# A change to a kernel

A Trainium2 kernel in raw Bass. Each change is traced through the code before it is run; then its result is given, and at the end why.

## The inputs

The reference program's inputs, by name, type and shape:

~~~text
L0_attn_x: float32 [2, 1024, 128]
L0_attn_Wq: float32 [128, 128]
L0_attn_Wk: float32 [128, 128]
L0_attn_Wv: float32 [128, 128]
L0_attn_Wo: float32 [128, 128]
L0_attn_W_down_kv: float32 [128, 32]
L0_attn_W_up_k: float32 [32, 128]
L0_attn_W_up_v: float32 [32, 128]
L0_ffn_router_w: float32 [160, 128]
L0_ffn_expert_bias: float32 [160]
L0_ffn_w_gate: float32 [160, 64, 128]
L0_ffn_w_down: float32 [160, 128, 64]
L0_ffn_w_gate_shared: float32 [64, 128]
L0_ffn_w_down_shared: float32 [128, 64]
L1_attn_M_init: float32 [128, 128]
L1_attn_eta_w: float32 [128]
L1_attn_eta_b: float32 [1]
L1_attn_alpha_w: float32 [128]
L1_attn_alpha_b: float32 [1]
L1_attn_gate_w: float32 [128]
L1_attn_gate_b: float32 [1]
L1_attn_vg_w1: float32 [128, 128]
L1_attn_vg_w2: float32 [128, 128]
L1_ffn_gate_w: float32 [8, 128]
L1_ffn_w13_weight: float32 [8, 512, 128]
L1_ffn_w2_weight: float32 [8, 128, 256]
~~~

## The kernel

This version passes the check below. Parts that the changes do not touch are left out, as marked.

~~~python
from contextlib import ExitStack
import concourse.bass as bass
import numpy as np
from concourse import mybir
F32 = mybir.dt.float32
BF16 = mybir.dt.bfloat16
F32R = mybir.dt.float32r
I32 = mybir.dt.int32
ALU = mybir.AluOpType
ACT = mybir.ActivationFunctionType
AX = mybir.AxisListType
P = 128
B, S, D = 2, 1024, 128
T = B * S
NT = T // P
G = 4
GW = T // G
TPG = NT // G
H, HD = 16, 8
NH = B * H
QT = S // P
LAT = 32
PAIRS = 9
CLAMP = 10000.0
DECAY = 0.01 * 0.01
SCALE = 1.0 / (float(np.sqrt(np.float32(D))) + 1e-8)
# ... lines 27 to 38 left out
RING = 8
BOUND = 40.0
TW = 2 * S - P
CREDIT = 2
class Link:
    def __init__(self, eng, sem):
        self.eng, self.sem, self.n, self.turn = eng, sem, 0, 0
    def sign(self, ins):
        ins.then_inc(self.sem, 1)
        self.n += 1
        return ins
    def wait(self):
        self.eng.wait_ge(self.sem, self.n + self.turn)
    def __call__(self, ins):
        self.sign(ins)
        self.wait()
        return ins
    def end_loop(self, turns, per_turn):
        self.n, self.turn = self.n + (turns - 1) * per_turn, 0
def build(nc, a, out):
    with ExitStack() as ctx:
        def sb(name, shape, dt=F32):
            return ctx.enter_context(nc.sbuf_tensor(name, shape, dt))
        def sem(name):
            return ctx.enter_context(nc.semaphore(name))
        def dram(name, shape, dt):
            return nc.dram_tensor(name, shape, dt, kind="Internal").ap()
# ... lines 66 to 70 left out
        def bank(n):
            return wide[n // 2][:, (n % 2) * 512:(n % 2) * 512 + 512]
        x = sb("x", [P, NT, D])
        xn = sb("xn", [P, NT, D])
        xnT = sb("xnT", [P, T])
# ... lines 76 to 78 left out
        ident = sb("ident", [P, P])
        half = sb("half", [P, NT])
        wq = sb("wq", [P, D])
        wk = sb("wk", [P, D])
        wv = sb("wv", [P, D])
        wo = sb("wo", [P, D])
# ... lines 85 to 93 stand in the diff
        v_flat = v_heads[:, :, :, :].rearrange("p n t d -> p (n t d)")
        o_heads = sb("o_heads", [P, QT, NH + 1, HD])
        q_stack = [[sb(f"q_stack{s}{u}", [P, S], BF16) for u in range(2)] for s in range(2)]
# ... lines 97 to 111 stand in the diff
        minus_bound = sb("minus_bound", [P, 1])
        evac = [sb(f"evac{u}", [P, GW]) for u in range(2)]
        o_sum = [sb(f"o_sum{u}", [P, QT // 2, 2, HD + 1]) for u in range(2)]
# ... lines 115 to 133 left out
        xl = sb("xl", [P, T], F32R)
        raw_pairs = (3, 2)
# ... lines 136 to 141 stand in the diff
            return [w_parts[:, u * 4 * D + (2 + k) * D:u * 4 * D + (3 + k) * D] for k in range(2)]
        def ffn_parts(u, j):
# ... lines 144 to 146 left out
        hh = [sb(f"hh{u}", [P, GW], F32R) for u in range(2)]
        hl = [sb(f"hl{u}", [P, GW], F32R) for u in range(2)]
# ... lines 149 to 155 left out
        ones = sb("ones", [P, P])
# ... lines 157 to 174 left out
        m_norm = sb("m_norm", [P, 4, B])
        out_sum = [sb(f"out_sum{b}", [P, CH]) for b in range(B)]
        memT = big[:, 3 * T:4 * T]
        def across(ap, n):
            return bass.AP(ap.tensor, ap.offset, [list(ap.ap[0]), [0, n]])
# ... lines 180 to 188 left out
        taken = choice(24, 8)
        marked = choice(32, 16)
# ... lines 191 to 198 stand in the diff
        w2_dram = dram("w_ffn_parts", [FT_N, P, 6 * D], F32)
        x_loaded = sem("x_loaded")
        w_loaded = sem("w_loaded")
        consts = sem("consts")
        table = sem("table")
# ... lines 204 to 208 left out
        xn_ready = sem("xn_ready")
        xnT_psum = sem("xnT_psum")
# ... lines 211 to 234 stand in the diff
        bound_root = sem("bound_root")
        flag_ready = sem("flag_ready")
        first_half = sem("first_half")
        whole = sem("whole")
        corner_done = sem("corner_done")
        exp_done = sem("exp_done")
        pv_done = sem("pv_done")
        v_loaded = sem("v_loaded")
# ... lines 243 to 250 stand in the diff
        exp_ready = sem("exp_ready")
        prT_psum = sem("prT_psum")
        prT_ready = sem("prT_ready")
        o_psum = sem("o_psum")
# ... lines 255 to 343 left out
            return t.rearrange("b (t p) d -> p (b t) d", p=P)
        def ready(eng, s, n):
            eng.wait_ge(s, n + (1 + CREDIT))
        def free(eng, s, n, buffers=2):
            eng.wait_ge(s, n + (1 + CREDIT - buffers))
        def logits1(g):
            return wide[2 + g % 2][:].rearrange("p (b e) -> p b e", b=2)[:, :, 0:2 * NE]
        block = ctx.enter_context(nc.Block())
        @block.sync
        def _(sp):
# ... lines 354 to 362 left out
            sp.dma_start(b_pair[:], bass.AP(a["b_tok"].tensor, 0, [[1, 2], [1, 1]])).then_inc(w2_loaded, 16)
            sp.dma_start(b_tok[:], bass.AP(a["b_tok"].tensor, 0, [[0, P], [1, 3]])).then_inc(w2_loaded, 16)
# ... lines 365 to 368 left out
            def load_raw(i, u):
                n, w = raw_pairs[u], a["w_exp"]
                sp.dma_start(w_raw[u][:, 0:n * 2 * D].rearrange("p (m n) -> p m n", m=n),
                             w[bass.ds(i * 5 + 3 * u, n), :, :].rearrange("m p n -> p m n")).then_inc(raw_loaded[u], 16)
# ... lines 373 to 375 left out
            def save_parts(i, u):
# ... lines 377 to 380 left out
                if u == 1:
                    sp.dma_start(w2_dram[bass.ds(i, 1), :, :].rearrange("m p n -> p (m n)"), xl[:, 8 * D:14 * D].bitcast(F32))\
                        .then_inc(w_saved[1], 16)
            for u in range(2):
# ... lines 385 to 414 stand in the diff
                for u in range(2):
                    ready(sp, scores_done, i * (2 * QT) + ((u + 1) * QT - 1))
                    load_stacks(i * 2 + (2 + u), u)
# ... lines 418 to 426 stand in the diff
                save_parts(NH // 2 - 1, u)
            def load_pair(m, u):
                sp.dma_start(w_parts[:, u * 4 * D:u * 4 * D + 2 * D].bitcast(F32), w_dram[bass.ds(m, 1), :, 0:2 * D].rearrange("m p n -> p (m n)"))\
# ... lines 430 to 436 left out
            def load_rows(m, u):
                sp.dma_start(cb[u], bass.AP(c_dram.tensor, m * (2 * T), [[0, EI], [T, 2], [1, T]])).then_inc(cb_loaded[u], 16)
# ... lines 439 to 446 left out
            for g in range(G):
                cols = slice(g * GW, (g + 1) * GW)
# ... lines 449 to 483 left out
        def _(pool):
            link = Link(pool, pool_link)
# ... lines 486 to 497 stand in the diff
                    pool.wait_ge(var_ready, G * k + g + 1)
# ... lines 499 to 532 stand in the diff
            pool.wait_ge(v_ready, G)
            fast = pool.value_load(flag[0:1, 0:1], min_val=0, max_val=1)
            def take_values(n, u):
                pool.tensor_copy(v_cur[u][:, :, 0:HD], v_flat[:, bass.ds(n * (QT * HD), QT * HD)].rearrange("p (t d) -> p t d", t=QT))\
                    .then_inc(v_loaded, 1)
            def spread_ones(m):
                return bass.AP(ones[:].tensor, ones[:].offset, [list(ones[:].ap[0]), [0, m], [0, 2], [0, EI]])
            def split_chunk(i, u):
                n = raw_pairs[u]
                raw = w_raw[u][:, 0:n * 2 * D].rearrange("p (m k e i) -> p m k e i", m=n, k=2, e=2)
                gate = staged[u][:, 0:n * 4 * D].rearrange("p (m k i e) -> p m k e i", m=n, k=4, e=2)
                down = staged[u][:, 0:n * 4 * D].rearrange("p (m k e i) -> p m k e i", m=n, k=4, e=2)
                pool.wait_ge(raw_loaded[u], i * (16 * (u + 1)) + 16 * (u + 1))
                pool.wait_ge(w_saved[u], i * (16 * (u + 1)) + 16)
                link.sign(pool.tensor_tensor(gate[:, :, 0, :, :], raw[:, :, 0, :, :], spread_ones(n), ALU.mult))
                link.sign(pool.tensor_tensor(down[:, :, 2, :, :], raw[:, :, 1, :, :], spread_ones(n), ALU.mult))
                if u == 1:
                    link.sign(pool.tensor_tensor(xl[:, 8 * D:11 * D], w_raw[1][:, 4 * D:7 * D], across(ones[:, 0:1], 3 * D), ALU.mult))
                link.wait()
                pool.tensor_tensor(gate[:, :, 1, :, :], raw[:, :, 0, :, :], gate[:, :, 0, :, :].bitcast(F32), ALU.subtract)
                ins = pool.tensor_tensor(down[:, :, 3, :, :], raw[:, :, 1, :, :], down[:, :, 2, :, :].bitcast(F32), ALU.subtract)
                if u == 1:
                    ins = pool.tensor_tensor(xl[:, 11 * D:14 * D], w_raw[1][:, 4 * D:7 * D], xl[:, 8 * D:11 * D].bitcast(F32), ALU.subtract)
                ins.then_inc(w_split, 1)
# ... lines 557 to 577 stand in the diff
            link.sign(pool.memset(hid[0], 0.0))
            link(pool.memset(hid[1], 0.0))
            pool.sem_inc(moe_zero, 1)
# ... lines 581 to 584 left out
            link.wait()
            pool.sem_inc(halves_zero, 1)
# ... lines 587 to 595 left out
            link.wait()
            pool.sem_inc(ffn_zero, 1)
# ... lines 598 to 604 left out
            for n in range(NCH):
                pool.wait_ge(norm_sq, n + 1)
                pool.tensor_tensor(m_norm[:, 2, :], m_norm[:, 1, :], root[:, 0:B], ALU.pow).then_inc(norm_ready, 1)
            norm(3)
# ... lines 609 to 620 stand in the diff
                    act.wait_ge(xnT_psum, n + 1)
                    cols = slice(g * GW, (g + 1) * GW)
                    if k == 1 and g == 0:
                        act.wait_ge(w_saved[0], 16 + NH // 2 * 16)
                    if k % 2:
                        act.activation(xh[:, cols], bank(n % 2), ACT.Copy)
                    act.activation(xnT[:, cols], bank(n % 2), ACT.Copy).then_inc(xnT_ready, 1)
                    if k == 2 and g:
                        token_gates(g - 1)
                if k == 2:
                    token_gates(G - 1)
# ... lines 632 to 677 stand in the diff
                act.sem_inc(exp_done, CREDIT)
                with act.Fori(0, NH // 2) as i:
                    for c in range(2 * QT):
                        n = i * (2 * QT) + c
                        ready(act, corner_done, n)
                        ready(act, whole, n)
                        act.wait_ge(pv_done, n + 1)
# ... lines 685 to 690 stand in the diff
                    for c in range(2 * QT + 1):
                        if c < 2 * QT:
# ... lines 693 to 696 left out
                            act.activation(pr[c % 2], sc[c % 2], ACT.Exp, bias=row[:, c % 2, 1:2],
                                           accum_out=row[:, c % 2, 2:3]).then_inc(exp_ready, 1)
                        if c >= 1:
# ... lines 700 to 702 left out
                            act.activation(prT[(c - 1) % 2], wide[2][:], ACT.Copy).then_inc(prT_ready, 1)
            for g in range(G):
                act.wait_ge(oT_psum, g + 1)
                act.activation(oT[:, g * GW:(g + 1) * GW], bank(g % 2), ACT.Copy).then_inc(oT_ready, 1)
# ... lines 707 to 718 left out
            for g in range(G):
                cols = slice(g * GW, (g + 1) * GW)
# ... lines 721 to 752 left out
            for n in range(NCH):
                act.wait_ge(scale_ready, n + 1)
                for b in range(B):
                    act.wait_ge(mz_psum[b], n + 1)
                    act.activation(silu_z[b][:], bank(b)[:, 0:CH], ACT.Silu, scale=m_norm[:, 3, b:b + 1],
                                   accum_out=h_sum[b][:]).then_inc(mz_silu[b], 1)
# ... lines 759 to 786 left out
        def _(pe):
            pe.wait_ge(consts, 1)
            def norm(k, read_group=None):
                for g in range(G):
                    n = G * k + g
                    pe.wait_ge(xn_ready, n + 1)
                    if g >= 2:
                        pe.wait_ge(xnT_ready, n - 1)
                    for t in range(TPG):
                        ins = pe.transpose(bank(n % 2)[:, t * P:(t + 1) * P], xn[:, g * TPG + t, :], ident[:])
                    ins.then_inc(xnT_psum, 1)
                    if read_group and g:
                        read_group(g - 1)
                if read_group:
                    read_group(G - 1)
# ... lines 802 to 845 stand in the diff
            pe.matmul(bank(4)[:, 0:1], ones[0:1, :], bound[0:1, 1:2], start=True, stop=True).then_inc(bound_psum, 1)
            pe.wait_ge(stacks_zero, 1)
            pe.wait_ge(flag_ready, 1)
            fast = pe.value_load(flag[0:1, 0:1], min_val=0, max_val=1)
            with pe.If(fast == 1):
                pe.sem_inc(first_half, CREDIT)
                pe.sem_inc(whole, CREDIT)
                pe.sem_inc(pv_done, RING)
                pe.sem_inc(evacT_psum, CREDIT)
                def scores(i, c):
                    n, u, k = i * (2 * QT) + c, c // QT % 2, c % QT
# ... lines 857 to 863 stand in the diff
                            ins = pe.matmul(wide[c % 2][:, lo:mid], k_stack[0][u][:, keys], q_stack[1][u][:, lo:mid],
# ... lines 865 to 868 left out
                        ins.then_inc((first_half, whole)[j], 1)
                def products(i, c):
# ... lines 871 to 875 left out
                    for done_step in (c - 1, c):
                        at_ring = done_step % RING * S
                        for h in range(2):
                            at = 32 * (2 * (done_step % 2) + h)
# ... lines 880 to 883 left out
                def turn(n, u, half_):
# ... lines 885 to 906 left out
            with pe.Else():
                pe.sem_inc(s_psum, CREDIT)
                pe.sem_inc(prT_psum, CREDIT)
                pe.sem_inc(o_psum, CREDIT)
                with pe.Fori(0, NH // 2) as i:
                    for c in range(2 * QT + 2):
# ... lines 913 to 919 stand in the diff
                                                k_stack[1][u][:, k * 512:(k + 1) * 512], start=True, stop=True)
# ... lines 921 to 1120 left out
            with pe.Fori(0, FT_N // CB) as i:
                for c in range(turn_):
                    n, u, g = i * turn_ + c, c // G, c % G
                    cols = slice(g * GW, (g + 1) * GW)
# ... lines 1125 to 1143 left out
        def _(dve):
            link = Link(dve, dve_link)
            def norm(k):
                for g in range(G + 1):
# ... lines 1148 to 1162 left out
                    if g >= 1:
# ... lines 1164 to 1169 left out
                        link.wait()
# ... lines 1171 to 1174 left out
            def low_x(k, g):
                cols = slice(g * GW, (g + 1) * GW)
                dve.wait_ge(xnT_ready, G * k + g + 1)
# ... lines 1178 to 1235 stand in the diff
                def diagonal_tile(i, c):
                    n, k = i * (2 * QT) + c, c % QT
                    ready(dve, first_half, n)
                    tile = wide[c % 2][:, k * P:(k + 1) * P]
                    dve.tensor_tensor(tile, tile, corner[:], ALU.mult).then_inc(corner_done, 1)
                def evacuate(i, c):
                    u = c // QT
                    n = i * 2 + u
                    dve.wait_ge(pv_done, i * (2 * QT) + (c + RING))
                    free(dve, evacT_psum, n)
                    dve.tensor_copy(evac[1 - u][:], bank(4 + 1 - u)).then_inc(evac_ready, 1)
# ... lines 1247 to 1283 left out
                evacuate(NH // 2, 0)
                for part in range(3):
                    finish(NH, 0, part)
# ... lines 1287 to 1293 stand in the diff
                with dve.Fori(0, NH // 2) as i:
                    per_turn = 2 * QT * 4
                    slink.turn = i * per_turn
                    for c in range(2 * QT + 2):
                        if c < 2 * QT:
                            n, q = i * (2 * QT) + c, c % QT
                            at = S - P - q * P
                            ready(dve, s_psum, n)
                            free(dve, exp_ready, n)
                            dve.tensor_tensor(sc[c % 2], wide[c % 2][:], unfold[:, at:at + S], ALU.mult).then_inc(s_clamped, 1)
# ... lines 1304 to 1307 left out
                            dve.tensor_scalar(row[:, c % 2, 1:2], row[:, c % 2, 0:1], -1.0, None, ALU.mult).then_inc(max_ready, 1)
# ... lines 1309 to 1536 left out
~~~

## The check

Each version is built for the chip and then run in the instruction-level simulator with its race detector on. The run must end, and the outputs must be finite and agree with the reference within bounds. A version can fail by a data race, a semaphore race, a deadlock, NaN or inf, wrong values, a read of memory that it has not written, or a refusal by the build. The simulator fills memory that was never written with NaN and refuses most reads of bytes that still belong to an earlier tile. The race detector takes semaphore waits and drains, with what follows from them, as order. Queue order serves between TensorE's matmuls and transposes, except in the row-tile case below; on another engine it does not order a compute instruction's write after an earlier compute instruction's read, whatever the distance. It also counts as data races, when nothing orders them, two engines on one PSUM bank and 32-partition quadrant, reads included; two matmuls from different row tiles of one tiling mode into one bank and quadrant; and two Pool instructions in which different Q7 cores both read or both write the same 16 partitions, the cores being counted from each operand's start partition. A wait on an engine's compute instruction covers its earlier compute instructions. Most reads of SBUF or PSUM bytes last written under another tensor's name are refused, padding included.

## Change 1, to the kernel above

~~~diff
--- before.py
+++ after.py
@@ -85,9 +85,13 @@
         w_down = sb("w_down", [P, LAT])
         w_up = sb("w_up", [LAT, 2 * D])
         big = sb("big", [P, 4 * T])
-        kvT = big[:, 0:512]
-        latT = big[0:LAT, 512:1024]
-        qk_f = [big[:, 1024 + u * 1024:2048 + u * 1024].rearrange("p (w t) -> p w t", w=2) for u in range(2)]
+        w_T = big[:, 2 * S:2 * S + P]
+        a_T = big[0:LAT, 2 * S + P:2 * S + 2 * P]
+        a_up = big[:, 2 * S + 2 * P:2 * S + 4 * P]
+        late_f = big[:, 2 * S + 4 * P:3 * S]
+        diagonal = big[:, 4736:4736 + P].bitcast(I32)
+        near = big[:, 4736 + P:4736 + 2 * P]
+        ratio = big[:, 4736 + 2 * P:4736 + 3 * P]
         distance = big[:, 5120:5120 + TW].bitcast(I32)
         time = big[:, 7104:7104 + S].bitcast(I32)
         v_heads = sb("v_heads", [P, NH, QT, HD])
@@ -97,15 +101,20 @@
         k_stack = [[sb(f"k_stack{s}{u}", [P, S], BF16) for u in range(2)] for s in range(2)]
         v_cur = [sb(f"v_cur{u}", [P, QT, 32]) for u in range(2)]
         ring = sb("ring", [P, RING * S])
-        parts = [t.bitcast(BF16).rearrange("p (s i t) -> p s i t", s=4, i=3) for t in (ring[:, 0:3 * S], big[:, 5 * S:8 * S])]
-        qk_sq = ring[:, 3 * S:4 * S].rearrange("p (w t) -> p w t", w=2)
-        folded = ring[:, 4 * S:6 * S].rearrange("p (s t) -> p s t", s=4)
+        parts = [ring[:, u * 3 * S:(u + 1) * 3 * S].bitcast(BF16).rearrange("p (s i t) -> p s i t", s=4, i=3) for u in range(2)]
+        qk_f = [t.rearrange("p (w t) -> p w t", w=2)
+                for t in (ring[:, 6 * S:7 * S], ring[:, 7 * S:8 * S], big[:, 0:S], big[:, S:2 * S])]
+        late_size = 3 * GW // 2
+        late_parts = [xn[:, :, :].rearrange("p t d -> p (t d)")[:, k * late_size:(k + 1) * late_size] for k in range(2)]
+        late_parts += [big[:, 5 * S + k * late_size:5 * S + (k + 1) * late_size] for k in range(4)]
+        late_parts += [xnT[:, k * late_size:(k + 1) * late_size] for k in range(2)]
+        late_parts = [t.bitcast(BF16).rearrange("p (i t) -> p i t", i=3) for t in late_parts]
         fold = sb("fold", [P, 2, S])
         decay = sb("decay", [P, TW])
         unfold = sb("unfold", [P, TW])
         corner = sb("corner", [P, P])
         head_ones = sb("head_ones", [P, H])
-        qk_sums = sb("qk_sums", [P, 2 * G])
+        qk_sums = sb("qk_sums", [P, G])
         sq_max = sb("sq_max", [H, 2 * G])
         bound = sb("bound", [P, 8])
         flag = sb("flag", [1, 1], I32)
@@ -136,6 +145,10 @@
         w_raw = [big[:, 3 * S:3 * S + 6 * D], big[:, 3 * S + 6 * D:3 * S + 13 * D]]
         w_parts = sb("w_parts", [P, CB * 6 * D], F32R)
         staged = [xh, xl]
+        folded_q, folded_k = [[t.rearrange("p (w t) -> p w t", w=2) for t in pair] for pair in (
+            (decay[:, 0:S], xn[:, :, :].rearrange("p t d -> p (t d)")[:, 0:S]),
+            (unfold[:, 0:S], xn[:, :, :].rearrange("p t d -> p (t d)")[:, S:2 * S]))]
+        qk_sq = [big[:, (5 + u) * S:(6 + u) * S].rearrange("p (w t) -> p w t", w=2) for u in range(2)]
         def up_parts(u):
             return [w_parts[:, u * 4 * D + k * D:u * 4 * D + (k + 1) * D] for k in range(2)]
         def down_parts(u):
@@ -191,8 +204,8 @@
         combine2 = sb("combine2", [P, NT, NE2])
         c2T = fold[0:NE2, :, :].rearrange("p a b -> p (a b)")
         gated = [evac[u][:] for u in range(2)]
-        q_dram = [dram(f"q_parts{s}", [NH, 5, HD, S], BF16) for s in range(2)]
-        k_dram = [dram(f"k_parts{s}", [NH, 3, HD, S], BF16) for s in range(2)]
+        q_dram = [dram(f"q_parts{s}", [NH, 3, HD, S], BF16) for s in range(2)]
+        k_dram = [dram(f"k_parts{s}", [NH, HD, 3, S], BF16) for s in range(2)]
         c_dram = dram("c_rows", [NE, T], F32)
         c2_dram = dram("c2_rows", [NE2, T], F32)
         w_dram = dram("w_pairs", [MT_N, P, 4 * D], F32)
@@ -211,24 +224,26 @@
         xnT_ready = sem("xnT_ready")
         stored = sem("stored")
         q_psum = sem("q_psum")
-        kv_psum = sem("kv_psum")
-        kv_ready = sem("kv_ready")
-        lat_psum = sem("lat_psum")
-        lat_ready = sem("lat_ready")
         k_psum = sem("k_psum")
         v_psum = sem("v_psum")
         q_ready = sem("q_ready")
         k_ready = sem("k_ready")
         v_ready = sem("v_ready")
-        parts_ready = sem("parts_ready")
-        parts_saved = [sem(f"parts_saved{u}") for u in range(2)]
+        parts_saved = sem("parts_saved")
+        w_up_psum = sem("w_up_psum")
+        w_up_ready = sem("w_up_ready")
+        folds_ready = sem("folds_ready")
+        late_ready = sem("late_ready")
+        q_folded = sem("q_folded")
+        k_folded = sem("k_folded")
+        q_cast = sem("q_cast")
+        k_cast = sem("k_cast")
+        late_saved = sem("late_saved")
         stacks_zero = sem("stacks_zero")
         stacks_loaded = [sem(f"stacks_loaded{u}") for u in range(2)]
         sq_psum = sem("sq_psum")
         qk_sq_ready = sem("qk_sq_ready")
         sq_taken = sem("sq_taken")
-        folded_ready = sem("folded_ready")
-        part_cast = sem("part_cast")
         bound_psum = sem("bound_psum")
         bound_part = sem("bound_part")
         bound_sq = sem("bound_sq")
@@ -243,8 +258,7 @@
         evac_ready = sem("evac_ready")
         evacT_psum = sem("evacT_psum")
         head_ready = sem("head_ready")
-        fast_link = sem("fast_link")
-        slow_link = sem("slow_link")
+        heads_link = sem("heads_link")
         s_psum = sem("s_psum")
         s_clamped = sem("s_clamped")
         max_ready = sem("max_ready")
@@ -385,30 +399,39 @@
                 load_raw(0, u)
             def load_stacks(n, u):
                 for v in range(2):
-                    sp.dma_start(q_stack[v][u][0:PAIRS * HD, :], bass.AP(q_dram[v].tensor, n * (5 * HD * S),
-                                                                         [[S, 3 * HD], [HD * S, 3], [1, S]]))\
-                        .then_inc(stacks_loaded[u], 16)
-                    sp.dma_start(k_stack[v][u][0:PAIRS * HD, :], bass.AP(k_dram[v].tensor, n * (3 * HD * S),
+                    sp.dma_start(q_stack[v][u][0:PAIRS * HD, :], bass.AP(q_dram[v].tensor, n * (3 * HD * S),
                                                                          [[S, 3 * HD], [0, 3], [1, S]]))\
                         .then_inc(stacks_loaded[u], 16)
-            for g in range(G):
-                b, o = g // 2, (g % 2) * GW
-                if g == 2:
-                    sp.wait_ge(parts_saved[0], 16 * 16)
-                    sp.wait_ge(parts_saved[1], 16 * 16)
-                    sp.wait_ge(stacks_zero, 1)
-                    load_stacks(0, 0)
-                    load_stacks(1, 1)
-                sp.wait_ge(parts_ready, g + 1)
-                for w, drams in ((0, q_dram), (2, k_dram)):
-                    if w == 2:
-                        sp.wait_ge(part_cast, 6 * (g + 1))
-                    for v in range(2):
-                        rows = drams[v][b * H:(b + 1) * H]
-                        for i in range(rows.shape[1]):
-                            sp.dma_start(rows[:, i, :, o:o + GW], parts[g % 2][:, w + v, i % 3, :]).then_inc(parts_saved[g % 2], 16)
-            for u in range(2):
-                sp.wait_ge(parts_saved[u], 2 * 16 * 16)
+                    for i in range(3):
+                        sp.dma_start(k_stack[v][u][i * 3 * HD:(i + 1) * 3 * HD, :],
+                                     bass.AP(k_dram[v].tensor, n * (3 * HD * S), [[S, 3 * HD], [1, S]])).then_inc(stacks_loaded[u], 16)
+            def rows_of(drams, g, w):
+                return drams[w][g // 2 * H:(g // 2 + 1) * H, :, :, g % 2 * GW:(g % 2 + 1) * GW]
+            def store_k(g, w, part, saved):
+                sp.dma_start(rows_of(k_dram, g, w).rearrange("h d i t -> (h d) i t"), part).then_inc(saved, 16)
+            for g in range(2):
+                for i in range(3):
+                    if i < 2:
+                        sp.wait_ge(q_cast, 2 * g + i + 1)
+                    else:
+                        sp.wait_ge(q_folded, 3 * g + 3)
+                    for w in range(2):
+                        sp.dma_start(rows_of(q_dram, g, w)[:, i, :, :], parts[g][:, w, i, :]).then_inc(parts_saved, 16)
+                sp.wait_ge(k_folded, 3 * g + 3)
+                for w in range(2):
+                    store_k(g, w, parts[g][:, 2 + w, :, :], parts_saved)
+            sp.wait_ge(parts_saved, 2 * 8 * 16)
+            sp.wait_ge(stacks_zero, 1)
+            load_stacks(0, 0)
+            load_stacks(1, 1)
+            def store_late(k):
+                sp.wait_ge(late_ready, k + 1)
+                g, w = 2 + k // 4, k % 2
+                if k % 4 < 2:
+                    for i in range(3):
+                        sp.dma_start(rows_of(q_dram, g, w)[:, i, :, :], late_parts[k][:, i, :]).then_inc(late_saved, 16)
+                else:
+                    store_k(g, w, late_parts[k], late_saved)
             sp.wait_ge(flag_ready, 1)
             fast = sp.value_load(flag[0:1, 0:1], min_val=0, max_val=1)
             def next_heads(i, scores_done):
@@ -418,9 +441,20 @@
                     save_parts(i, u)
                     load_raw(i + 1, u)
             with sp.If(fast == 1):
-                with sp.Fori(0, NH // 2 - 1) as i:
+                for i in range(7):
+                    next_heads(i, whole)
+                    if i == 0:
+                        store_late(0)
+                        store_late(1)
+                    if i < 6:
+                        store_late(i + 2)
+                sp.wait_ge(late_saved, 2 * 8 * 16)
+                with sp.Fori(7, NH // 2 - 1) as i:
                     next_heads(i, whole)
             with sp.Else():
+                for k in range(8):
+                    store_late(k)
+                sp.wait_ge(late_saved, 2 * 8 * 16)
                 with sp.Fori(0, NH // 2 - 1) as i:
                     next_heads(i, s_psum)
             for u in range(2):
@@ -486,12 +520,21 @@
             link(pool.memset(ident[:], 0.0))
             pool.affine_select(out=ident[:], in_=ident[:], compare_op=ALU.not_equal, fill=1.0, base=0,
                                pattern=[[-1, P]], channel_multiplier=1).then_inc(consts, 1)
+            pool.iota(time, [[1, S]], base=-(S // 2), channel_multiplier=0).then_inc(table, 1)
+            pool.iota(diagonal, [[1, P]], base=0, channel_multiplier=-1).then_inc(table, 1)
             link(pool.memset(half[:], -0.5))
             link(pool.memset(root[:], 0.5))
             link(pool.memset(ones[:], 1.0))
             link(pool.memset(m_norm[:], 0.0))
-            pool.iota(distance, [[1, TW]], base=-(S - P), channel_multiplier=-1).then_inc(table, 1)
-            pool.iota(time, [[1, S]], base=-(S // 2), channel_multiplier=0).then_inc(table, 1)
+            for u in range(2):
+                link(pool.memset(v_cur[u][:], 0.0))
+                link.sign(pool.memset(v_cur[u][:, :, HD:HD + 1], 1.0))
+            link(pool.memset(head_ones[:], 1.0))
+            link(pool.affine_select(out=head_ones[:], in_=head_ones[:], compare_op=ALU.is_ge, fill=0.0, base=0,
+                                    pattern=[[-HD, H]], channel_multiplier=1))
+            pool.affine_select(out=head_ones[:], in_=head_ones[:], compare_op=ALU.is_ge, fill=0.0, base=HD - 1,
+                               pattern=[[HD, H]], channel_multiplier=-1).then_inc(consts, 1)
+            pool.wait_ge(consts, 2)
             def norm(k):
                 for g in range(G):
                     ts = slice(g * TPG, (g + 1) * TPG)
@@ -499,34 +542,20 @@
                     link(pool.tensor_scalar(rstd[:, ts], mv[:, ts, 1], EPS, None, ALU.add))
                     pool.tensor_tensor(rstd[:, ts], rstd[:, ts], half[:, ts], ALU.pow).then_inc(rstd_ready, 1)
             norm(0)
-            link(pool.memset(head_ones[:], 1.0))
-            link(pool.affine_select(out=head_ones[:], in_=head_ones[:], compare_op=ALU.is_ge, fill=0.0, base=0,
-                                    pattern=[[-HD, H]], channel_multiplier=1))
-            link(pool.affine_select(out=head_ones[:], in_=head_ones[:], compare_op=ALU.is_ge, fill=0.0, base=HD - 1,
-                                    pattern=[[HD, H]], channel_multiplier=-1))
-            for u in range(2):
-                for v in range(2):
-                    link.sign(pool.memset(q_stack[v][u][:], 0.0))
-                    link.sign(pool.memset(k_stack[v][u][:], 0.0))
-                link(pool.memset(v_cur[u][:], 0.0))
-                link.sign(pool.memset(v_cur[u][:, :, HD:HD + 1], 1.0))
-            link.sign(pool.memset(evac[1][:], 1.0))
-            link.sign(pool.memset(ring[:, 6 * S:8 * S], 0.0))
-            link.wait()
-            pool.sem_inc(stacks_zero, 1)
-            pool.wait_ge(table, 5)
-            for g in range(G):
-                o = (g % 2) * GW
-                pool.wait_ge(k_ready, g + 1)
-                for w in range(2):
-                    if g:
-                        pool.wait_ge(part_cast, 6 * g)
-                    pool.tensor_tensor(folded[:, 2 + w, :], qk_f[g % 2][:, 1, :], fold[:, w, o:o + GW], ALU.mult).then_inc(folded_ready, 1)
-                for i in range(2):
-                    for w in range(2):
-                        pool.wait_ge(part_cast, 6 * g + 2 * i + w + 1)
-                        pool.tensor_tensor(folded[:, 2 + w, :], folded[:, 2 + w, :], parts[g % 2][:, 2 + w, i, :], ALU.subtract)\
-                            .then_inc(folded_ready, 1)
+            def late_part(k):
+                g, s_ = 2 + k // 4, k % 4
+                part, cols = late_parts[k], slice(g % 2 * GW, (g % 2 + 1) * GW)
+                if k:
+                    pool.wait_ge(late_ready, k)
+                link(pool.tensor_tensor(late_f, qk_f[g][:, s_ // 2, :], fold[:, s_ % 2, cols], ALU.mult))
+                link(pool.tensor_copy(part[:, 0, :], late_f))
+                link(pool.tensor_tensor(late_f, late_f, part[:, 0, :], ALU.subtract))
+                link(pool.tensor_copy(part[:, 1, :], late_f))
+                pool.tensor_tensor(part[:, 2, :], late_f, part[:, 1, :], ALU.subtract).then_inc(late_ready, 1)
+            pool.wait_ge(k_ready, 3)
+            pool.wait_ge(k_folded, 6)
+            late_part(0)
+            late_part(1)
             pool.wait_ge(bound_sq, 1)
             pool.tensor_tensor(bound[0:1, 1:2], bound[0:1, 0:1], root[0:1, 0:1], ALU.pow).then_inc(bound_root, 1)
             pool.wait_ge(flag_ready, 1)
@@ -557,21 +586,43 @@
             for u in range(2):
                 pool.sem_inc(w_saved[u], 16)
             first = link.n
-            def all_heads(wait_products):
+            def begin_heads():
                 link.n = first
                 take_values(0, 0)
                 take_values(1, 1)
+                for t in (hh, hl):
+                    for u in range(2):
+                        link.sign(pool.tensor_copy(t[u][:], across(m_norm[:, 0, 0:1], GW)))
+                link.wait()
+            def two_heads(i, wait_products, late=None):
+                for u in range(2):
+                    split_chunk(i, u)
+                    if late and u == 0:
+                        late_part(late)
+                    wait_products(i, u)
+                    take_values(i * 2 + (2 + u), u)
+            def fast_products(i, u):
+                pool.wait_ge(pv_done, i * (2 * QT) + ((u + 1) * QT + RING))
+            def slow_products(i, u):
+                ready(pool, o_psum, i * (2 * QT) + ((u + 1) * QT - 1))
+            with pool.If(fast == 1):
+                begin_heads()
+                for i in range(7):
+                    two_heads(i, fast_products, i + 2 if i < 6 else None)
+                with pool.Fori(7, NH // 2 - 1) as i:
+                    link.turn = i * 5 - 7 * 5
+                    two_heads(i, fast_products)
+                link.end_loop(NH // 2 - 1 - 7, 5)
+            with pool.Else():
+                begin_heads()
+                pool.iota(distance, [[1, TW]], base=-(S - P), channel_multiplier=-1).then_inc(table, 1)
+                pool.wait_ge(table, 6)
+                for k in range(2, 8):
+                    late_part(k)
                 with pool.Fori(0, NH // 2 - 1) as i:
                     link.turn = i * 5
-                    for u in range(2):
-                        split_chunk(i, u)
-                        wait_products(i, u)
-                        take_values(i * 2 + (2 + u), u)
+                    two_heads(i, slow_products)
                 link.end_loop(NH // 2 - 1, 5)
-            with pool.If(fast == 1):
-                all_heads(lambda i, u: pool.wait_ge(pv_done, i * (2 * QT) + ((u + 1) * QT + RING)))
-            with pool.Else():
-                all_heads(lambda i, u: ready(pool, o_psum, i * (2 * QT) + ((u + 1) * QT - 1)))
             for u in range(2):
                 split_chunk(NH // 2 - 1, u)
             pool.wait_ge(o_all, 1)
@@ -609,12 +660,13 @@
         @block.scalar
         def _(act):
             link = Link(act, act_link)
+            act.wait_ge(table, 1)
+            link(act.activation(fold[:, 0, :], time, ACT.Exp, scale=-DECAY))
+            act.activation(fold[:, 1, :], time, ACT.Exp, scale=DECAY).then_inc(folds_ready, 1)
             act.wait_ge(table, 2)
-            link(act.activation(decay[:], distance, ACT.Abs))
-            act.activation(decay[:], decay[:], ACT.Exp, scale=-DECAY).then_inc(table, 1)
-            act.activation(unfold[:], distance, ACT.Exp, scale=-DECAY).then_inc(table, 1)
-            link(act.activation(fold[:, 0, :], time, ACT.Exp, scale=-DECAY))
-            act.activation(fold[:, 1, :], time, ACT.Exp, scale=DECAY).then_inc(table, 1)
+            link(act.activation(near, diagonal, ACT.Abs))
+            link(act.activation(corner[:], near, ACT.Exp, scale=-DECAY))
+            act.activation(ratio, diagonal, ACT.Exp, scale=-DECAY).then_inc(folds_ready, 1)
             def norm(k):
                 for g in range(G):
                     n = G * k + g
@@ -632,46 +684,57 @@
             def token_gates(g):
                 act.wait_ge(tok_psum, g + 1)
                 act.activation(tok_rows[:, g * GW:(g + 1) * GW], bank(2 + g % 2)[0:2, :], ACT.Sigmoid, bias=b_pair[:]).then_inc(tok_ready, 1)
-            def cast(g, i):
-                if g >= 2 and i == 0:
-                    act.wait_ge(parts_saved[g % 2], 16 * 16)
-                for w in range(2):
-                    act.wait_ge(folded_ready, 6 * g + 2 * i + w + 1)
-                    act.activation(parts[g % 2][:, 2 + w, i, :], folded[:, 2 + w, :], ACT.Copy).then_inc(part_cast, 1)
-            norm(0)
-            for g in range(G):
-                act.wait_ge(kv_psum, g + 1)
-                act.activation(kvT, bank(3), ACT.Copy).then_inc(kv_ready, 1)
+            for n, (to, from_) in enumerate(((w_T, bank(7)[:, 0:P]), (a_T, bank(7)[0:LAT, P:2 * P]), (a_up, bank(7)[:, 2 * P:4 * P]))):
+                act.wait_ge(w_up_psum, n + 1)
+                act.activation(to, from_, ACT.Copy).then_inc(w_up_ready, 1)
+            def take_xnT(g):
+                act.wait_ge(xnT_psum, g + 1)
+                act.activation(xnT[:, g * GW:(g + 1) * GW], bank(g % 2), ACT.Copy).then_inc(xnT_ready, 1)
+            def take_qk(g):
                 act.wait_ge(q_psum, g + 1)
-                if g >= 2:
-                    act.wait_ge(parts_ready, g - 1)
-                    act.wait_ge(folded_ready, 6 * (g - 1))
-                act.activation(qk_f[g % 2][:, 0, :], bank(2), ACT.Copy, scale=SCALE).then_inc(q_ready, 1)
-                if g:
-                    cast(g - 1, 0)
-                act.wait_ge(lat_psum, g + 1)
-                act.activation(latT, bank(4)[0:LAT, :], ACT.Copy).then_inc(lat_ready, 1)
+                act.activation(qk_f[g][:, 0, :], bank(2 + g % 2), ACT.Copy, scale=SCALE).then_inc(q_ready, 1)
                 act.wait_ge(k_psum, g + 1)
-                act.activation(qk_f[g % 2][:, 1, :], bank(5), ACT.Copy).then_inc(k_ready, 1)
-                if g:
-                    cast(g - 1, 1)
+                act.activation(qk_f[g][:, 1, :], bank(4 + g % 2), ACT.Copy).then_inc(k_ready, 1)
+            def take_v(g):
                 act.wait_ge(v_psum, g + 1)
                 b, t0 = g // 2, (g % 2) * TPG
                 for t in range(TPG):
                     ins = act.activation(v_heads[:, b * H:(b + 1) * H, t0 + t, :],
                                          bank(6)[:, t * P:(t + 1) * P].rearrange("p (h d) -> p h d", h=H), ACT.Copy)
                 ins.then_inc(v_ready, 1)
+            def cast_q(g, i):
+                act.wait_ge(q_folded, 3 * g + i + 1)
+                act.activation(parts[g][:, 0:2, i, :], folded_q[g], ACT.Copy).then_inc(q_cast, 1)
+            def cast_k(g, i):
+                act.wait_ge(k_folded, 3 * g + i + 1)
+                act.activation(parts[g][:, 2:4, i, :], folded_k[g], ACT.Copy).then_inc(k_cast, 1)
+            def square(g):
                 act.wait_ge(k_ready, g + 1)
-                if g:
-                    act.wait_ge(sq_psum, 2 * g)
-                for w in range(2):
-                    act.activation(qk_sq[:, w, :], qk_f[g % 2][:, w, :], ACT.Square,
-                                   accum_out=qk_sums[:, w * G + g:w * G + g + 1]).then_inc(qk_sq_ready, 1)
-                if g:
-                    cast(g - 1, 2)
-            for i in range(3):
-                cast(G - 1, i)
-            act.wait_ge(parts_saved[0], 2 * 16 * 16)
+                if g >= 2:
+                    act.wait_ge(sq_psum, 2 * (g - 1))
+                act.activation(qk_sq[g % 2], qk_f[g], ACT.Square, accum_out=qk_sums[:, g:g + 1]).then_inc(qk_sq_ready, 1)
+            take_xnT(0)
+            take_xnT(1)
+            take_qk(0)
+            take_xnT(2)
+            cast_q(0, 0)
+            cast_k(0, 0)
+            take_qk(1)
+            cast_q(0, 1)
+            cast_k(0, 1)
+            take_xnT(3)
+            cast_q(1, 0)
+            take_v(0)
+            take_qk(2)
+            cast_k(1, 0)
+            take_v(1)
+            cast_q(1, 1)
+            cast_k(1, 1)
+            take_qk(3)
+            for g in range(G):
+                square(g)
+            take_v(2)
+            take_v(3)
             act.wait_ge(flag_ready, 1)
             fast = act.value_load(flag[0:1, 0:1], min_val=0, max_val=1)
             with act.If(fast == 1):
@@ -685,6 +748,11 @@
                         act.activation(ring[:, c % RING * S:(c % RING + 1) * S], wide[c % 2][:], ACT.Exp,
                                        bias=minus_bound[:]).then_inc(exp_done, 1)
             with act.Else():
+                act.wait_ge(table, 3)
+                act.activation(decay[:], distance, ACT.Abs).then_inc(table, 1)
+                act.wait_ge(table, 4)
+                act.activation(decay[:], decay[:], ACT.Exp, scale=-DECAY).then_inc(table, 1)
+                act.activation(unfold[:], distance, ACT.Exp, scale=-DECAY).then_inc(table, 1)
                 act.sem_inc(exp_ready, CREDIT)
                 act.sem_inc(prT_ready, CREDIT)
                 with act.Fori(0, NH // 2) as i:
@@ -802,44 +870,47 @@
             def spare(n, count):
                 for _ in range(count):
                     pe.matmul(bank(n), xh[:, 0:P], xh[:, 0:GW], start=True, stop=True)
-            def squares_of(g):
-                if g == 0:
-                    pe.wait_ge(stacks_zero, 1)
-                for w in range(2):
-                    pe.wait_ge(qk_sq_ready, 2 * g + w + 1)
-                    if g:
-                        pe.wait_ge(sq_taken, 2 * (g - 1) + w + 1)
-                    pe.matmul(bank(7 * w)[0:H, :], head_ones[:], qk_sq[:, w, :], start=True, stop=True).then_inc(sq_psum, 1)
-            norm(0)
             pe.wait_ge(w_loaded, 7 * 16)
-            for g in range(G):
-                cols = xnT[:, g * GW:(g + 1) * GW]
-                pe.wait_ge(xnT_ready, g + 1)
-                if g:
-                    pe.wait_ge(kv_ready, g)
-                pe.matmul(bank(3), wk[:], cols, start=True, stop=False)
-                pe.matmul(bank(3), wv[:], cols, start=False, stop=True).then_inc(kv_psum, 1)
-                if g:
-                    pe.wait_ge(q_ready, g)
-                pe.matmul(bank(2), wq[:], cols, start=True, stop=True).then_inc(q_psum, 1)
-                if g:
-                    squares_of(g - 1)
-                pe.wait_ge(kv_ready, g + 1)
-                if g:
-                    pe.wait_ge(lat_ready, g)
-                pe.matmul(bank(4)[0:LAT, :], w_down[:], kvT, start=True, stop=True).then_inc(lat_psum, 1)
-                pe.wait_ge(lat_ready, g + 1)
-                if g:
-                    pe.wait_ge(k_ready, g)
-                pe.matmul(bank(5), w_up[:, 0:D], latT, start=True, stop=True).then_inc(k_psum, 1)
+            pe.matmul(bank(7)[:, 0:P], wk[:], ident[:], start=True, stop=False)
+            pe.matmul(bank(7)[:, 0:P], wv[:], ident[:], start=False, stop=True).then_inc(w_up_psum, 1)
+            pe.wait_ge(w_up_ready, 1)
+            pe.matmul(bank(7)[0:LAT, P:2 * P], w_down[:], w_T, start=True, stop=True).then_inc(w_up_psum, 1)
+            pe.wait_ge(w_up_ready, 2)
+            pe.matmul(bank(7)[:, 2 * P:4 * P], a_T, w_up[:], start=True, stop=True).then_inc(w_up_psum, 1)
+            def values_of(g):
                 if g:
                     pe.wait_ge(v_ready, g)
                 for t in range(TPG):
-                    ins = pe.matmul(bank(6)[:, t * P:(t + 1) * P], latT[:, t * P:(t + 1) * P], w_up[:, D:2 * D],
+                    ins = pe.matmul(bank(6)[:, t * P:(t + 1) * P], xnT[:, g * GW + t * P:g * GW + (t + 1) * P], a_up[:, D:2 * D],
                                     start=True, stop=True)
                 ins.then_inc(v_psum, 1)
-            squares_of(G - 1)
-            pe.matmul(bank(6)[0:1, 0:2 * G], ones[:, 0:1], qk_sums[:], start=True, stop=True).then_inc(bound_psum, 1)
+            def products_of(g):
+                cols = xnT[:, g * GW:(g + 1) * GW]
+                pe.wait_ge(xnT_ready, g + 1)
+                if g == 0:
+                    pe.wait_ge(w_up_ready, 3)
+                if g >= 2:
+                    pe.wait_ge(q_ready, g - 1)
+                    pe.wait_ge(k_ready, g - 1)
+                pe.matmul(bank(2 + g % 2), wq[:], cols, start=True, stop=True).then_inc(q_psum, 1)
+                pe.matmul(bank(4 + g % 2), a_up[:, 0:D], cols, start=True, stop=True).then_inc(k_psum, 1)
+                if g:
+                    values_of(g - 1)
+            def squares_of(g):
+                for w in range(2):
+                    n = 2 * g + w
+                    pe.wait_ge(qk_sq_ready, g + 1)
+                    if n >= 3:
+                        pe.wait_ge(sq_taken, n - 2)
+                    pe.matmul(bank((7, 0, 1)[n % 3])[0:H, :], head_ones[:], qk_sq[g % 2][:, w, :], start=True, stop=True).then_inc(sq_psum, 1)
+            norm(0, products_of)
+            pe.wait_ge(consts, 2)
+            for g in range(G):
+                squares_of(g)
+            values_of(G - 1)
+            pe.wait_ge(v_ready, G)
+            pe.wait_ge(k_ready, G)
+            pe.matmul(bank(6)[0:1, 0:G], ones[:, 0:1], qk_sums[:], start=True, stop=True).then_inc(bound_psum, 1)
             pe.wait_ge(bound_part, 1)
             pe.transpose(bank(5)[0:1, 0:H], bound[0:H, 4:5], ident[0:H, 0:H]).then_inc(bound_psum, 1)
             pe.wait_ge(bound_root, 1)
@@ -857,7 +928,7 @@
                     free(pe, exp_done, n)
                     keys = slice(k * P, (k + 1) * P)
                     if k == 0:
-                        pe.wait_ge(stacks_loaded[u], i * 64 + 64 * (1 + c // (2 * QT)))
+                        pe.wait_ge(stacks_loaded[u], i * 128 + 128 * (1 + c // (2 * QT)))
                     for j, h in enumerate((k // 4, 1 - k // 4)):
                         lo, hi, mid = h * 512, (h + 1) * 512, min(max(k * P, h * 512), (h + 1) * 512)
                         if mid > lo:
@@ -913,7 +984,7 @@
                         if c < 2 * QT:
                             n, u, q = i * (2 * QT) + c, c // QT, c % QT
                             if q == 0:
-                                pe.wait_ge(stacks_loaded[u], i * 64 + 64)
+                                pe.wait_ge(stacks_loaded[u], i * 128 + 128)
                             free(pe, s_clamped, n)
                             for k in range(S // 512):
                                 ins = pe.matmul(wide[c % 2][:, k * 512:(k + 1) * 512], q_stack[0][u][:, q * P:(q + 1) * P],
@@ -1178,58 +1249,69 @@
                 if k == 1 and g == 0:
                     dve.wait_ge(w_saved[1], 16 + NH // 2 * 32)
                 dve.tensor_tensor(xl[:, cols], xnT[:, cols], xh[:, cols].bitcast(F32), ALU.subtract).then_inc(xl_ready, 1)
-            link(dve.memset(evac[0][:], 0.0))
-            for t in (hh, hl):
-                for u in range(2):
-                    link.sign(dve.tensor_copy(t[u][:], evac[0][:]))
+            for u in range(2):
+                for v in range(2):
+                    for stack in (q_stack, k_stack):
+                        ins = dve.memset(stack[v][u][:], 0.0)
+                        if (u, v, stack) != (1, 1, k_stack):
+                            link.sign(ins)
+            link.wait()
+            ins.then_inc(stacks_zero, 1)
             norm(0)
-            def largest_squares(g):
-                for w in range(2):
-                    dve.wait_ge(sq_psum, 2 * g + w + 1)
-                    dve.tensor_reduce(sq_max[:, w * G + g:w * G + g + 1], bank(7 * w)[0:H, :], AX.X, ALU.max).then_inc(sq_taken, 1)
-            dve.wait_ge(table, 5)
-            for g in range(G):
-                o = (g % 2) * GW
+            def twice(ap):
+                return bass.AP(ap.tensor, ap.offset, [list(ap.ap[0]), [0, 2], [1, GW]])
+            def fold_q(g):
                 dve.wait_ge(q_ready, g + 1)
                 if g:
-                    dve.wait_ge(parts_ready, g)
-                if g >= 2:
-                    dve.wait_ge(parts_saved[g % 2], 16 * 16)
-                for w in range(2):
-                    link.sign(dve.tensor_tensor(folded[:, w, :], qk_f[g % 2][:, 0, :], fold[:, w, o:o + GW], ALU.mult))
-                link.wait()
-                for i in range(3):
-                    for w in range(2):
-                        ins = dve.tensor_copy(parts[g % 2][:, w, i, :], folded[:, w, :])
-                        if i < 2 or w == 0:
-                            link.sign(ins)
-                    link.wait()
-                    if i < 2:
-                        for w in range(2):
-                            link.sign(dve.tensor_tensor(folded[:, w, :], folded[:, w, :], parts[g % 2][:, w, i, :], ALU.subtract))
-                        link.wait()
-                ins.then_inc(parts_ready, 1)
-                if g:
-                    largest_squares(g - 1)
-            largest_squares(G - 1)
+                    dve.wait_ge(xnT_psum, G)
+                dve.tensor_tensor(folded_q[g], twice(qk_f[g][:, 0, :]), fold[:, :, g * GW:(g + 1) * GW], ALU.mult).then_inc(q_folded, 1)
+            def fold_k(g):
+                dve.wait_ge(k_ready, g + 1)
+                dve.tensor_tensor(folded_k[g], twice(qk_f[g][:, 1, :]), fold[:, :, g * GW:(g + 1) * GW], ALU.mult).then_inc(k_folded, 1)
+            def rest_q(g, i):
+                dve.wait_ge(q_cast, 2 * g + i + 1)
+                to = folded_q[g] if i == 0 else parts[g][:, 0:2, 2, :]
+                dve.tensor_tensor(to, folded_q[g], parts[g][:, 0:2, i, :], ALU.subtract).then_inc(q_folded, 1)
+            def rest_k(g, i):
+                dve.wait_ge(k_cast, 2 * g + i + 1)
+                to = folded_k[g] if i == 0 else parts[g][:, 2:4, 2, :]
+                dve.tensor_tensor(to, folded_k[g], parts[g][:, 2:4, i, :], ALU.subtract).then_inc(k_folded, 1)
+            dve.wait_ge(folds_ready, 1)
+            fold_q(0)
+            fold_k(0)
+            rest_q(0, 0)
+            rest_k(0, 0)
+            fold_q(1)
+            rest_q(0, 1)
+            rest_k(0, 1)
+            fold_k(1)
+            rest_q(1, 0)
+            rest_k(1, 0)
+            rest_q(1, 1)
+            rest_k(1, 1)
+            for n in range(2 * G):
+                dve.wait_ge(sq_psum, n + 1)
+                at = n % 2 * G + n // 2
+                dve.tensor_reduce(sq_max[:, at:at + 1], bank((7, 0, 1)[n % 3])[0:H, :], AX.X, ALU.max).then_inc(sq_taken, 1)
             dve.wait_ge(sq_taken, 2 * G)
             link(dve.tensor_reduce(bound[0:H, 2:4], sq_max[:].rearrange("p (w g) -> p w g", w=2), AX.X, ALU.max))
             dve.tensor_tensor(bound[0:H, 4:5], bound[0:H, 2:3], bound[0:H, 3:4], ALU.mult).then_inc(bound_part, 1)
             dve.wait_ge(bound_psum, 2)
-            link(dve.tensor_reduce(bound[0:1, 5:6], bank(6)[0:1, 0:2 * G], AX.X, ALU.add))
+            link(dve.tensor_reduce(bound[0:1, 5:6], bank(6)[0:1, 0:G], AX.X, ALU.add))
             link(dve.tensor_reduce(bound[0:1, 6:7], bank(5)[0:1, 0:H], AX.X, ALU.max))
             dve.scalar_tensor_tensor(bound[0:1, 0:1], bound[0:1, 5:6], 0.0, bound[0:1, 6:7], ALU.mult, ALU.add).then_inc(bound_sq, 1)
+            dve.wait_ge(folds_ready, 2)
+            link.sign(dve.reciprocal(ratio, ratio))
+            dve.wait_ge(bound_root, 1)
+            dve.tensor_scalar(flag[:], bound[0:1, 1:2], BOUND, None, ALU.is_le).then_inc(flag_ready, 1)
+            link(dve.memset(bank(5), 1.0))
+            link(dve.tensor_tensor(corner[:], corner[:], ratio, ALU.mult))
             dve.wait_ge(bound_psum, 3)
             link(dve.tensor_scalar(minus_bound[:], bank(4)[:, 0:1], -1.0, None, ALU.mult))
-            diagonal = slice(S - P, S)
-            link(dve.reciprocal(corner[:], unfold[:, diagonal]))
-            link(dve.memset(bank(5), 1.0))
-            link(dve.tensor_tensor(corner[:], decay[:, diagonal], corner[:], ALU.mult))
-            dve.tensor_scalar(flag[:], bound[0:1, 1:2], BOUND, None, ALU.is_le).then_inc(flag_ready, 1)
             dve.wait_ge(flag_ready, 1)
             fast = dve.value_load(flag[0:1, 0:1], min_val=0, max_val=1)
             with dve.If(fast == 1):
-                flink = Link(dve, fast_link)
+                flink = Link(dve, heads_link)
                 dve.sem_inc(corner_done, CREDIT)
                 dve.sem_inc(evac_ready, CREDIT)
                 dve.sem_inc(head_ready, CREDIT)
@@ -1287,7 +1369,8 @@
                 ready(dve, head_ready, NH)
                 dve.sem_inc(o_all, 1)
             with dve.Else():
-                slink = Link(dve, slow_link)
+                dve.wait_ge(table, 6)
+                slink = Link(dve, heads_link)
                 dve.sem_inc(s_clamped, CREDIT)
                 dve.sem_inc(max_ready, CREDIT)
                 dve.sem_inc(o_ready, CREDIT)
~~~

### Trace

1. The hunks in order.
   - Buffers: `kvT`, `latT` and the old `qk_f` give way to `w_T`, `a_T`, `a_up`, `late_f`, `diagonal`, `near` and `ratio` in `big`. `parts` moves to `ring` 0..6S and `qk_f` to `ring` 6S..8S plus `big` 0..2S. `late_parts` lie in `xn`, `big` 5S..8S and `xnT`.
   - `folded_q` and `folded_k` alias `decay`, `unfold` and `xn`; `qk_sq` takes `big` 5S..7S.
   - DRAM: `q_dram` becomes [NH,3,HD,S] and `k_dram` [NH,HD,3,S].
   - Semaphores: `q_folded`, `k_folded`, `q_cast`, `k_cast`, `late_*`, `w_up_*` and `folds_ready` are new; `parts_saved` becomes a single one.
   - SP: new stores, new `load_stacks`, and the first seven head turns unrolled.
   - Pool: iotas and constants moved, `late_part` added, the head loop split.
   - ACT: new start-up order, one `square` per group, slow tables moved into Else.
   - PE: folded weights in bank 7, q in banks 2/3, k in 4/5, squares in 7/0/1; stack waits become 128.
   - DVE: stack memsets, fold and rest steps, flag and corner reordered.

2. Do the new places in `big` overlap? `w_T` 2048..2176, `a_T` 2176..2304, `a_up` 2304..2560, `late_f` 2560..3072, `w_raw` 3072..4736, `diagonal`/`near`/`ratio` 4736..5120. These are disjoint. `qk_sq[1]` covers 6144..7168 and meets `time` at 7104. ACT reads `time` for `fold`, DVE waits `folds_ready` 1 before `fold_q(0)`, and ACT waits `q_folded` before any `square`. That chain closes it.

3. Do the stacks pair the right rows? q lands at partition (iq*8+d)*3+j = 24iq+3d+j. k copy i lands at 24i+3d+ik, because `k_dram` rows run d then i. The d agrees on all 72 rows and all nine pairs appear. DMAs per u: 2*(1+3) = 8, times 16 = 128, as in `i * 128 + 128`.

4. Are the folded weights right? `wk.T + wv.T` goes to `w_T`; `w_down.T @ w_T` to `a_T` [32,128]; `a_T.T @ w_up` to `a_up` [128,256]. PE waits `w_up_ready` 1 and 2 between the steps, so ACT has left bank 7 each time; `w_up_ready` 3 stands before the first use of `a_up`. The shapes and the algebra agree.

5. Does start-up lock? PE reaches `products_of(0)` after the second transposes; ACT offers `take_xnT(0)`, `take_xnT(1)`, `take_qk(0)`. PE's fourth transposes need `xnT_ready` 2, so `xnT_psum` reaches 4 without `take_qk(1)`, and `fold_q(1)` can go on once `take_qk(1)` gives `q_ready` 2. `values_of(1)` needs `v_ready` 1, from `take_v(0)`, which stands behind `cast_q(1, 0)` (`q_folded` 4). DVE delivers that. `take_qk(3)` needs only `values_of(1)` passed. No cycle appears.

6. Which DVE instruction makes each value of `q_folded`? The printed order is `fold_q(0)` = 1, `rest_q(0, 0)` = 2, `fold_q(1)` = 3, `rest_q(0, 1)` = 4, `rest_q(1, 0)` = 5, `rest_q(1, 1)` = 6. `fold_q(1)` stands ahead of `rest_q(0, 1)`, so the numbering 3*g+i+1 is broken at 3 and 4. For k the order is `fold_k(0)`, `rest_k(0, 0)`, `rest_k(0, 1)`, `fold_k(1)`, which keeps the numbering.

7. Who waits on those values? `cast_q(0, 0)` waits 1 and `cast_q(0, 1)` waits 2; both are right. `cast_q(1, 0)` waits 4 and so covers `fold_q(1)` at 3. `cast_q(1, 1)` waits 5, right. SP for g=0, i=2 runs `sp.wait_ge(q_folded, 3 * g + 3)`, that is 3, and then stores `parts[0][:, w, 2, :]`.

8. Is slot 2 of `parts[0]` written by then? Its writer is `rest_q(0, 1)`: `to = ... parts[g][:, 0:2, 2, :]`, whose increment is the fourth. The value 3 comes from `fold_q(1)`, which writes `folded_q[1]` in `xn`. SP's earlier waits are `q_cast` 1 and 2; `q_cast` 2 is the very event that lets `rest_q(0, 1)` begin (`dve.wait_ge(q_cast, 2 * g + i + 1)`). The next SP wait, `k_folded` 3, comes after the two stores are issued.

9. Could anything else order them? `rest_q(0, 1)` follows `fold_q(1)` on DVE, so a wait on the latter covers only earlier instructions. The DMA reads `ring` 0..3S as DVE writes it, with no path from the write to the read. The Trainium skill's page "DMA: Bandwidth & Descriptors" says any semaphore wait happens on the issuing sequencer and the DMA engines wait on none, so nothing delays the read. For g=1 SP waits 6, the last increment, which is correct.

10. Could this surface as an unwritten read instead? That slice has no printed earlier writer, so an early DMA might meet NaN. That depends on timing; the missing order holds on every schedule.

11. The late parts. `late_part(0)` overwrites `xn` after `k_folded` 6, past all reads of `folded_q[1]` and `folded_k[1]`. `late_saved` gets 16 DMAs, 256, as `2 * 8 * 16`. Heads 16 and up load at i=7, after that wait. These are ordered.

12. Pool's link counts. The fast branch adds 4 + 7*5 + 6*4 + 8*5 = 103; the slow one adds 4 + 24 + 15*5 = 103. They agree, so waits after the branches hold. In Else, `table` runs 3 to 6 with each waiter behind its producer.

13. Squares: bank order 7, 0, 1 with `sq_taken` n-2 frees the bank used at n-3, and `qk_sq_ready` 1 comes after `take_xnT(3)`, so banks 0 and 1 are drained. The removed memset of `ring[:, 6 * S:8 * S]` concerns slots now filled by `qk_f`; how the left-out product lines read them at the start is not visible.

14. Weighing: the SP wait for the third q part of group 0 is met one DVE instruction early, and its stores race with `rest_q(0, 1)`. An unwritten read would be a lesser, timing-dependent form of the same fault. The forecast is a data race.

Verdict before the run: it fails with a data race (chance of passing: 5 in 100).

### Result

The version failed with a data race.

~~~text
RaceCondition: Single-core race (core 0)
READ(ring) without proper synchronization with prior op WRITE(ring) which is DVE instruction #62, but this READ is only synchronized with DVE instructions through #61. The current op is SDMA packets on HWDGE queue of SP (qSPDynamicHW) engines 0,1,2,3,4,5,6,7,8,9,10,11,12,13,14,15 (#32 on engine 0).
Prior Instruction I-4444 : DVE TensorTensor wait:S[q_cast]>=2 out=[dt.bfloat16@ring_set+1024:[[16384, 128], [1536, 2], [1, 512]]] in=[dt.float32@decay_set:[[1920, 128], [1, 1024]], dt.bfloat16@ring_set+512:[[16384, 128], [1536, 2], [1, 512]]] op=AluOpType.subtract  update:S[q_folded]++1
Current Instruction I-87 :  SP DMACopy wait:S[q_folded]>=3 out=[dt.bfloat16@q_parts0_set+16384:[[24576, 16], [1024, 8], [1, 512]]] in=[dt.bfloat16@ring_set+1024:[[16384, 128], [1, 1], [1, 512]]] queue=qSPDynamicHW mode=Copy oob_is_err=True cce_op=AluOpType.bypass single_packet=False ant_dge_precooked=False  update:S[parts_saved]+=16
Prior Instruction Traceback:
  File 
~~~

## Trying a fix

Steps 6 to 9 found this fault: DVE #62 is `rest_q(0, 1)`, writing slot 2 at `ring` 1024, while SP's I-87 waits `q_folded` 3 and so reaches only #61. The wait must count 4 for group 0 and stay 6 for group 1.

~~~diff
--- before.py
+++ after.py
@@ -415,5 +415,5 @@
                         sp.wait_ge(q_cast, 2 * g + i + 1)
                     else:
-                        sp.wait_ge(q_folded, 3 * g + 3)
+                        sp.wait_ge(q_folded, 2 * g + 4)
                     for w in range(2):
                         sp.dma_start(rows_of(q_dram, g, w)[:, i, :, :], parts[g][:, w, i, :]).then_inc(parts_saved, 16)
~~~

The new count gives 4 for group 0, the increment of `rest_q(0, 1)`, and 6 for group 1, that of `rest_q(1, 1)`, so both slot 2 stores follow their writers. DVE order stays as it was, and no producer of those increments waits on an SP store, so no new cycle arises. The remaining risk is a second fault hidden behind this one, in the late parts or the left-out product lines. A pass is the likelier end. Chance of passing: 77 in 100.

The patched version passed the check.

The pass confirms that 4 orders the group 0 stores behind their writer; group 1 keeps its 6. It proves nothing for inputs that the check did not use, and no chip ran it. The patch cures the fault and gives up no overlap that a correct store could keep. "The wait must count 4" holds only for the printed DVE order: with `rest_q(0, 1)` issued before `fold_q(1)`, 3 would do. `cast_q(1, 0)` waits 4 where 3 suffices, which is harmless.

## Why change 1 failed

The deciding rule is that a semaphore wait met by a compute instruction's sign covers that instruction, that engine's earlier compute instructions and what follows from their own waits, but no later instruction of that engine; it comes from the check's text and from the message. Before the change `parts_ready` was signed once per group, by the last copy into slot 2, so SP's `g + 1` always named the writer's own sign.

A chip could give wrong values (not run): the Trainium skill's DMA page says DMA engines do not wait on semaphores, so unfinished third parts of q could reach `q_dram`.

On a chip. The patched version was run in the simulator only, so what it would do on a chip is not shown here.

The trace in hindsight. The forecast was right. Step 6, which numbered the six signs in printed order, decided it; steps 7 to 9 carried it to SP's wait and the missing path.

Step 9: "The DMA reads `ring` 0..3S" is too wide. That range is all of `parts[0]`; the stores of slot 2 read bf16 elements 1024 to 1536 and 2560 to 3072.

Step 5: "needs only `values_of(1)` passed" omits waits of `products_of(3)`: `xnT_ready` 4, `q_ready` 2 and `k_ready` 2. ACT gives all of them before `take_qk(3)`, so the conclusion stands, and the patched version ran to its end.

The result settles step 10: the race was reported, not an unwritten read. Step 13 left the initial reads of the ring to left-out lines; the patched version passed with them as they are.

To carry over. When one semaphore counts the steps of two groups and a change interleaves those groups on the producing engine, number the signs in issue order and compare each waiter's formula with the sign of the instruction that writes what it reads.
